# A change to a kernel

A Trainium2 kernel in Tile. Each change is traced through the code before it is run; then its result is given, and at the end why.

## The inputs

The reference program's inputs, by name, type and shape:

~~~text
L0_attn_x: float32 [4, 512, 128]
L0_attn_Wq: float32 [128, 128]
L0_attn_Wk: float32 [128, 128]
L0_attn_Wv: float32 [128, 128]
L0_attn_Wp: float32 [128, 128]
L0_attn_bp: float32 [128]
L0_attn_conv_w: float32 [128, 3]
L0_attn_conv_b: float32 [128]
L0_ffn_Wqkv: float32 [6, 128, 3072]
L0_ffn_q_scale: float32 [6, 64]
L0_ffn_k_scale: float32 [6, 64]
L0_ffn_Wo: float32 [6, 1024, 128]
L0_ffn_ln_g: float32 [6, 128]
L0_ffn_ln_b: float32 [6, 128]
L0_ffn_W1: float32 [6, 128, 682]
L0_ffn_b1: float32 [6, 682]
L0_ffn_W2: float32 [6, 341, 128]
L0_ffn_b2: float32 [6, 128]
L1_attn_Wq: float32 [128, 128]
L1_attn_Wk: float32 [128, 128]
L1_attn_Wv: float32 [128, 128]
L1_attn_Wo: float32 [128, 128]
L1_attn_alibi_slopes: float32 [16]
L1_attn_power: float32 [1]
L1_ffn_w_gate: int32 [384, 128]
L1_ffn_w_up: int32 [384, 128]
L1_ffn_w_down: int32 [128, 384]
~~~

## The kernel

This version passes the check below. Parts that the changes do not touch are left out, as marked.

~~~python
from contextlib import ExitStack
from itertools import cycle
import concourse.bass as bass
import concourse.tile as tile
from concourse import mybir
from concourse.masks import make_identity
from concourse._compat import with_exitstack
F32 = mybir.dt.float32
I32 = mybir.dt.int32
BF16 = mybir.dt.bfloat16
AF = mybir.ActivationFunctionType
ALU = mybir.AluOpType
AX = mybir.AxisListType
PSUM = bass.MemoryType.PSUM
P = 128
NB, S, D = 4, 512, 128
DEPTH = 6
H0, DH0 = 16, 64
INNER = H0 * DH0
DIN = int(D * 4 * 2 / 3)
HCH = ((0, 128), (128, 128), (256, DIN - 256))
WIN = 32
KW = 2 * WIN
H1, DH1 = 16, 8
VA = DH1 + 1
HID = 384
@with_exitstack
def sandwich(ctx: ExitStack, tc: tile.TileContext, a: dict, out: bass.AP):
    nc = tc.nc
    const = ctx.enter_context(tc.tile_pool(name="const", bufs=1))
    stream = ctx.enter_context(tc.tile_pool(name="stream", bufs=1))
    ident = const.tile([P, P], F32, name="ident")
    make_identity(nc, ident)
    mean_w = const.tile([P, P], F32, name="mean_w")
    nc.vector.memset(mean_w, 1.0 / D)
    eps = const.tile([P, 1], F32, name="eps")
    nc.vector.memset(eps, 1e-5)
    def load(pool, name, src, dtype=F32, **kw):
        t = pool.tile(list(src.shape), dtype, name=name, **kw)
        nc.sync.dma_start(out=t, in_=src)
        return t
    cent = load(const, "cent", a["cent"])
    x = [stream.tile([P, S], F32, name=f"x{b}") for b in range(NB)]
    for b in range(NB):
        nc.sync.dma_start(out=x[b], in_=a["x"][:, b * S : (b + 1) * S])
    SETS = {
# ... lines 47 to 49 left out
    NOSYNC = mybir.DependencyInfo(mybir.DependencyClass.NoSync, mybir.DependencyReason.DATA)
    phase = {"set": None, "load": None, "used": [], "kept": False}
    def table_act(out, in_, func, **kw):
        if SETS[func] != phase["set"]:
            load_set = nc.scalar.preload_act_table_set(SETS[func])
            for name in () if phase["kept"] else phase["used"]:
                tc.add_manual_dep(load_set.ins, name, NOSYNC, reason="table phase")
            phase.update(set=SETS[func], load=load_set.ins.name, used=[])
        done = nc.scalar.activation(out, in_, func, **kw)
        if not phase["kept"]:
            tc.add_manual_dep(done.ins, phase["load"], NOSYNC, reason="table phase")
        phase["used"].append(done.ins.name)
    def layernorm(work, mm, src, tag="ln_xc"):
        pm = mm.tile([P, S], F32, tag="mm", name="ln_pm")
        nc.tensor.matmul(pm, lhsT=mean_w, rhs=src, start=True, stop=True)
        xc = work.tile([P, S], F32, tag=tag, name="ln_xc")
        nc.vector.tensor_tensor(xc, src, pm, ALU.subtract)
        sd = work.tile([P, S], F32, tag="ln_sd", name="ln_sd")
        nc.scalar.activation(sd, xc, AF.Square)
        pv = mm.tile([P, S], F32, tag="mm", name="ln_pv")
        nc.tensor.matmul(pv, lhsT=mean_w, rhs=sd, start=True, stop=True)
        table_act(sd, pv, AF.Ln, bias=eps)
        table_act(sd, sd, AF.Exp, scale=-0.5)
        return xc, sd
    def add_normed(work, mm, xb, y, tag="ln_xc"):
        xc, r = layernorm(work, mm, y, tag)
        nc.vector.tensor_tensor(xc, xc, r, ALU.mult)
        nc.gpsimd.tensor_tensor(xb, xb, xc, ALU.add)
    stack = ctx.enter_context(ExitStack())
    cp = stack.enter_context(tc.tile_pool(name="f0c", bufs=1))
    wp = stack.enter_context(tc.tile_pool(name="f0w", bufs=2))
    ws = {}
    def loaded(i, n, src, **kw):
        ws[i][n] = load(wp, f"{n}_{i}", src, tag=n, **kw)
    def load_qkv(i, hf, n):
        if n == 0:
            ws.setdefault(i, {})["qkv", hf] = wp.tile(
                [P, 3 * S], F32, tag=f"wqkv{hf}", name=f"wqkv{hf}_{i}"
            )
        at = slice(n * S, (n + 1) * S)
        nc.sync.dma_start(out=ws[i]["qkv", hf][:, at], in_=a["f0_wqkv"][i, hf][:, at])
    def rotary(i, n):
        tab = ws[i][f"tab{n}"]
        nc.gpsimd.tensor_tensor(
            tab, tab, ws[i]["qks"][:, n].unsqueeze(1).unsqueeze(1).to_broadcast([P, 4, 2, DH0]),
            ALU.mult,
        )
    halves = (
        (slice(0, 64), slice(WIN, WIN + S)), (slice(64, P), slice(WIN + 1, WIN + S + 1))
    )
    cur = slice(WIN, WIN + S)
    z = [cp.tile([P, WIN + S + 1], F32, name=f"z{b}") for b in range(NB)]
    with tc.tile_pool(name="a0w", bufs=1) as awp, tc.tile_pool(name="a0", bufs=4) as work, \
            tc.tile_pool(name="a0mm", bufs=8, space=PSUM) as mm:
        wq = load(awp, "wq", a["a0_wq"])
        wkv = load(awp, "wkv", a["a0_wkv"])
        par = load(awp, "par", a["a0_par"])
        headmask = load(awp, "headmask", a["headmask"])
        wo = load(awp, "wo", a["a0_wp"])
        bp, cw, cb = par[:, 0:1], par[:, 1:4], par[:, 4:5]
        mask_f = load(awp, "mask_f", a["mask"])
        for hf in range(2):
            for n in range(3):
                load_qkv(0, hf, n)
        loaded(0, "qks", a["f0_qks"][0], bufs=1)
        for n in range(2):
            loaded(0, f"tab{n}", a["rot"][:, n])
            rotary(0, n)
        loaded(0, "wo", a["f0_wo"][0])
        for n in ("par", "w1", "w2"):
            loaded(0, n, a[f"f0_{n}"][0])
        mask = cp.tile([P, 2, 4 * KW], BF16, name="mask")
        nc.gpsimd.tensor_copy(mask, mask_f)
        identb = cp.tile([P, P], BF16, name="identb")
        nc.gpsimd.tensor_copy(identb, ident)
        mean_c = cp.tile([P, 1], F32, name="mean_c")
        nc.gpsimd.memset(mean_c, 1.0 / D)
        mhalf = cp.tile([P, 4], F32, name="mhalf")
        nc.gpsimd.memset(mhalf, -0.5)
        three = cp.tile([P, 1], F32, name="three")
        nc.gpsimd.memset(three, 3.0)
        for b in range(NB):
            nc.gpsimd.memset(z[b][:, 0 : WIN + 1], 0.0)
        def bank():
            return mm.tile([P, S], F32, tag="mm", name="pm")
        def tile_of(n, tag=None):
            return work.tile([P, S], F32, tag=tag or n, name=n)
        def spread(pc):
            sd = tile_of("sd")
            nc.scalar.activation(sd, pc, AF.Square)
            yield
            pv = bank()
            nc.tensor.matmul(pv, lhsT=mean_w, rhs=sd, start=True, stop=True)
            table_act(sd, pv, AF.Ln, bias=eps)
            table_act(sd, sd, AF.Exp, scale=-0.5)
            yield
            return sd
        def linear(b):
            for _ in range(2 * b):
                yield
            pc = bank()
            nc.tensor.matmul(pc, lhsT=cent, rhs=x[b], start=True, stop=True)
            r = yield from spread(pc)
            xn = tile_of("xn")
            nc.vector.tensor_tensor(xn, pc, r, ALU.mult)
# ... lines 155 to 157 left out
            for h in range(2):
                pk = bank().rearrange("p (t d) -> p t d", d=2 * D)
                for t in range(2):
# ... lines 161 to 163 left out
                    )
                pkv.append(pk)
            yield
            qT, kt = tile_of("qT"), work.tile([P, 4, D], F32, name="kt")
            eq, ek = tile_of("eq"), work.tile([P, 4, D], F32, name="ek")
            nc.vector.tensor_scalar_min(eq, pq, 0.0)
            table_act(eq, eq, AF.Exp)
            vt = work.tile([P, 4, D + 1], F32, name="vt")
# ... lines 172 to 193 left out
            kv = work.tile([P, D], F32, name="kv")
            nc.vector.tensor_tensor(kv, headmask, pst[:, 0:D], ALU.mult)
            ks = work.tile([P, D], F32, name="ks")
# ... lines 197 to 204 left out
            table_act(den, den, AF.Ln)
            table_act(den, den, AF.Exp, scale=-1.0)
            nc.vector.scalar_tensor_tensor(
                loc[:, 1:S], xn[:, 0 : S - 1], cw[:, 0:1], loc[:, 1:S], ALU.mult, ALU.add
# ... lines 209 to 217 left out
            nc.tensor.matmul(po, lhsT=wo, rhs=loc, start=True, stop=True)
            y = tile_of("y", "qT")
            nc.scalar.activation(y, po, AF.Identity, bias=bp)
            yield
            pc = bank()
            nc.tensor.matmul(pc, lhsT=cent, rhs=y, start=True, stop=True)
            r = yield from spread(pc)
            nc.vector.tensor_tensor(y, pc, r, ALU.mult)
            nc.vector.tensor_tensor(x[b], x[b], y, ALU.add)
            yield
            pc = bank()
            nc.tensor.matmul(pc, lhsT=cent, rhs=x[b], start=True, stop=True)
            r = yield from spread(pc)
            for rows, cols in halves:
                nc.vector.tensor_tensor(z[b][rows, cols], pc[rows, :], r[rows, :], ALU.mult)
        phase["kept"] = True
        with tc.manual_schedule():
            going = [linear(b) for b in range(NB)]
            while going:
                going = [g for g in going if next(g, going) is not going]
        phase["kept"] = False
    with tc.tile_pool(name="f0", bufs=2) as work, \
            tc.tile_pool(name="f0mm", bufs=4, space=PSUM) as mm, \
            tc.tile_pool(name="f0sc", bufs=1, space=PSUM) as scp, \
            tc.tile_pool(name="f0py", bufs=1, space=PSUM) as pyp, \
            tc.tile_pool(name="f0av", bufs=1, space=PSUM) as avp:
        steps = [(i, b, hf) for i in range(DEPTH) for b in range(NB) for hf in range(2)]
        LAST = 4 * len(steps)
        proj = {}
        def project(k, j):
            i, b, hf = steps[k]
            n, t = divmod(j, 4)
            if j == 0:
                proj[k] = {
                    "ss": work.tile([P, 2, 4, 8], F32, name="ss"), "r": {}, "sq": {}, "t12": {}
                }
            pp = mm.tile([P, S], F32, tag="mm", name="pp")
            nc.tensor.matmul(
                pp, lhsT=z[b][:, WIN + t * P : WIN + (t + 1) * P],
                rhs=ws[i]["qkv", hf][:, n * S : (n + 1) * S], start=True, stop=True,
            )
            proj[k]["pp"] = pp
        def rotate(k, j):
            i = steps[k][0]
            o, (n, t) = proj[k], divmod(j, 4)
            t12 = o["t12"][j] = work.tile([P, 2, 8, DH0], F32, name="t12")
            nc.vector.tensor_tensor(
                t12,
                o["pp"].rearrange("p (h d) -> p h d", d=DH0).unsqueeze(1)
                .to_broadcast([P, 2, 8, DH0]),
                ws[i][f"tab{n}"][:, t].unsqueeze(2).to_broadcast([P, 2, 8, DH0]),
                ALU.mult,
            )
            sq = o["sq"][j] = work.tile([P, S], F32, tag="ln_sd", name="sq")
            nc.scalar.activation(sq, o["pp"], AF.Square)
        def rotated(k, j):
            o, (n, t) = proj[k], divmod(j, 4)
            r = o["r"][j] = work.tile([P, 8, 2, 32], F32, tag="r", bufs=10, name="r")
            t12 = o["t12"].pop(j)
            t1 = t12[:, 0].rearrange("p h (s d) -> p h s d", d=32)
            t2 = t12[:, 1].rearrange("p h (s d) -> p h s d", d=32)
            nc.gpsimd.tensor_tensor(r, t1, t2[:, :, ::-1, :], ALU.add)
        def squared(k, j):
            o, (n, t) = proj[k], divmod(j, 4)
            nc.vector.tensor_reduce(
                o["ss"][:, n, t, :], o["sq"].pop(j).rearrange("p (h d) -> p h d", d=DH0), AX.X,
                ALU.add,
            )
        def norms(k):
            o = proj[k]
            rn = o["rn"] = work.tile([P, 2, 4, 8], F32, name="rn")
            table_act(rn, o["ss"], AF.Ln)
            table_act(rn, rn, AF.Exp, scale=-0.5)
        def refined(k):
            o, flat = proj[k], "p n t h -> p (n t h)"
            y, ss = o["rn"].rearrange(flat), o["ss"].rearrange(flat)
            tn = work.tile([P, 2 * 4 * 8], F32, name="tn")
            nc.gpsimd.tensor_tensor(tn, y, y, ALU.mult)
            nc.gpsimd.tensor_tensor(tn, tn, ss, ALU.mult)
            nc.gpsimd.tensor_tensor(tn, tn, three.to_broadcast([P, 2 * 4 * 8]), ALU.subtract)
            nc.gpsimd.tensor_tensor(tn, tn, mhalf[:, 0:1].to_broadcast([P, 2 * 4 * 8]), ALU.mult)
            nc.gpsimd.tensor_tensor(y, y, tn, ALU.mult)
        def normed(k, t):
            o = proj[k]
            v = o["r"][4 + t].rearrange("p h s d -> p h (s d)")
            nc.gpsimd.tensor_tensor(
                v, v, o["rn"][:, 1, t].unsqueeze(2).to_broadcast([P, 8, DH0]), ALU.mult
            )
        def turn_qk(k, j):
            o, (n, t) = proj[k], divmod(j, 4)
            if j == 0:
                o["qT"] = work.tile([P, 4, S], F32, name="qT")
            if j == 4:
                o["kT"] = work.tile([P, 4, WIN + S], F32, name="kT")
                nc.gpsimd.memset(o["kT"][:, :, 0:WIN], 0.0)
            flat = o["r"].pop(j).rearrange("p h s d -> p (h s d)")
            tp = mm.tile([P, 4, P], F32, tag="mm", name="tp")
            for p in range(4):
                nc.tensor.transpose(tp[:, p, :], flat[:, p * P : (p + 1) * P], ident)
            at = t * P + (WIN if n else 0)
            nc.scalar.copy(o["kT" if n else "qT"][:, :, at : at + P], tp)
        def value(k, t, copy):
            i, b, hf = steps[k]
            o = proj[k]
            if t == 0:
                o["vn"] = work.tile([P, 4, S], F32, name="vn")
            pv = mm.tile([P, S], F32, tag="mm", name="pv")
            nc.tensor.matmul(
                pv, lhsT=z[b][:, WIN + t * P : WIN + (t + 1) * P],
                rhs=ws[i]["qkv", hf][:, 2 * S :], start=True, stop=True,
            )
            copy(o["vn"][:, t, :], pv)
            if t == 3:
                vn = o["vn"]
                ve = work.tile([P, 4, S], F32, name="ve")
                nc.sync.dma_start(out=ve[0:96], in_=vn[0:96])
                nc.sync.dma_start(out=ve[96:P, 1:4], in_=vn[96:P, 0:3])
                nc.sync.dma_start(out=ve[96:P, 0], in_=vn[96:P, 3])
                o["vs"] = (ve, vn)
        def score(k, p):
            o = proj[k]
            sc = scp.tile([P, 2, S], F32, tag="sc", name="sc")
            scores = o["sc"] = sc[:, :, 0 : 4 * KW].rearrange("p e (j k) -> p e j k", k=KW)
            for w in range(4):
                for e in range(2):
                    rows = slice(64 * e, 64 * e + 64)
                    nc.tensor.matmul(
                        sc[32 * w : 32 * w + 32, e, 0 : 4 * KW],
                        lhsT=identb[rows, 64 * e : 64 * e + 32], rhs=mask[rows, int(w == 0)],
                        start=True, stop=False, skip_group_check=True,
                    )
            for j in range(4):
                for w in range(4):
                    q0 = j * P + w * WIN
                    for e in range(2):
                        rows = slice(64 * e, 64 * e + 64)
                        nc.tensor.matmul(
                            scores[32 * w : 32 * w + 32, e, j, :],
                            lhsT=o["qT"][rows, p, q0 : q0 + WIN],
                            rhs=o["kT"][rows, p, q0 : q0 + KW],
                            start=False, stop=True, skip_group_check=True,
                        )
            raw = sc[:, 0, 4 * KW : 4 * KW + 8].rearrange("p (e j) -> p e j", e=2)
            nc.vector.tensor_reduce(raw, scores, AX.X, ALU.max, negate=True)
            top = o["top"] = work.tile([P, 2, 4], F32, name="top")
            o["rq"] = o["rn"][:, 0, :, 2 * p : 2 * p + 2]
            nc.vector.tensor_tensor(top, raw, o["rq"].rearrange("p j e -> p e j"), ALU.mult)
            o["pr"] = work.tile([P, 2, 4, KW], F32, name="pr")
            o["den"] = work.tile([P, 2, 4], F32, name="den")
        def exponentials(k, e):
            o = proj[k]
            for j in range(4):
                table_act(
                    o["pr"][:, e, j, :], o["sc"][:, e, j, :], AF.Exp,
                    bias=o["top"][:, e, j : j + 1], scale=o["rq"][:, j, e : e + 1],
                    accum_out=o["den"][:, e, j : j + 1],
                )
        def normalise(k):
            o = proj[k]
            nc.vector.reciprocal(o["den"], o["den"])
            nc.gpsimd.tensor_tensor(
                o["pr"], o["pr"], o["den"].unsqueeze(3).to_broadcast([P, 2, 4, KW]), ALU.mult
            )
            return o["pr"]
        turns = []
        for n in range(3):
            t = cp.tile([P, 2, 2, 8, 32], F32, name=f"pT{n}")
            nc.vector.memset(t, 0.0)
            turns.append(t)
        turns = cycle(turns)
        def by_key(pr):
            blocks = work.tile([P, 2, 8, 32], F32, name="blocks")
            nc.vector.transpose(
                blocks.rearrange("p b n q -> p n b q"),
                pr.rearrange("p e j (b q) -> p (e j) b q", q=32),
            )
            pT = next(turns)
            for c in range(2):
                for half in range(2):
                    r = 64 * c + 32 * half
                    for b in range(2):
                        row = (r + 32 * b - 32) % P
                        nc.sync.dma_start(out=pT[row : row + 32, c, half], in_=blocks[r : r + 32, b])
            return pT
        def weighted(k, p, pT):
            vs = proj[k]["vs"]
            av = avp.tile([P, S], F32, name="av")
            for j in range(4):
                for c in range(2):
                    q0 = j * P + c * 64
                    for e in range(2):
                        nc.tensor.matmul(
                            av[64 * e : 64 * e + 64, q0 : q0 + 64],
                            lhsT=vs[c][:, j, (2 * p + e) * DH0 : (2 * p + e + 1) * DH0],
                            rhs=pT[:, c, :, 4 * e + j, :], start=True, stop=True,
                        )
            return av
        def output(i, c, t, py):
            nc.tensor.matmul(py, lhsT=ws[i]["wo"][:, c, :], rhs=t, start=(c == 0), stop=(c == 7))
        ff = {}
        LATE = (3, 4, 5, 6, 7, 7, 8, 9, 10, 11, 12, 13, 14)
        def ff_part(i, b, part):
            w, zb = ws[i], z[b]
            if part == 1:
                for rows, cols in halves:
                    nc.vector.tensor_tensor(
                        zb[rows, cols], zb[rows, cols], ff["py"][rows, :], ALU.add
                    )
            elif part == 2:
                pt = mm.tile([P, 4, P], F32, tag="mm", name="pt")
                for t in range(4):
                    nc.tensor.transpose(
                        pt[:, t, :], zb[:, WIN + t * P : WIN + (t + 1) * P], ident
                    )
                ff["xt"] = work.tile([P, 4, P], F32, tag="xt", bufs=1, name="xt")
                nc.scalar.copy(ff["xt"], pt)
            elif part == 3:
                st = work.tile([P, 4, 6], F32, tag="st", bufs=1, name="st")
                ff["mv"] = mv = work.tile([P, 4, 2], F32, tag="mv", bufs=1, name="mv")
                for t in range(4):
                    nc.vector.bn_stats(out=st[:, t, :], in_=ff["xt"][:, t, :])
                for t in range(4):
                    nc.vector.bn_aggr(out=mv[:, t, :], in_=st[:, t, :])
                rs = ff["rs"] = work.tile([P, 4], F32, name="rs")
                nc.vector.tensor_scalar_add(rs, mv[:, :, 1], 1e-5)
                nc.gpsimd.tensor_tensor(rs, rs, mhalf, ALU.pow)
            elif part == 4:
                xt, mean = ff["xt"], ff["mv"][:, :, 0:1]
                nc.gpsimd.tensor_tensor(xt, xt, mean.to_broadcast([P, 4, P]), ALU.subtract)
                rs = ff["rs"].unsqueeze(2)
                nc.gpsimd.tensor_tensor(xt, xt, rs.to_broadcast([P, 4, P]), ALU.mult)
            elif part == 5:
                px = mm.tile([P, 4, P], F32, tag="mm", name="px")
                for t in range(4):
                    nc.tensor.transpose(px[:, t, :], ff["xt"][:, t, :], ident)
                ff["xg"] = work.tile([P, S], F32, tag="xg", bufs=1, name="xg")
                nc.scalar.activation(
                    ff["xg"], px.rearrange("p t c -> p (t c)"), AF.Identity,
                    bias=w["par"][:, 5:6], scale=w["par"][:, 4:5],
                )
            elif part == 6:
                ff["gl"] = []
                for c, (h0, m) in enumerate(HCH):
                    pg = mm.tile([P, S], F32, tag="mm", name="pg")
                    nc.tensor.matmul(
                        pg[:m], lhsT=w["w1"][:, DIN + h0 : DIN + h0 + m], rhs=ff["xg"],
                        start=True, stop=True,
                    )
                    gl = work.tile([P, S], F32, tag="gl", bufs=3, name="gl")
                    table_act(gl[:m], pg[:m], AF.Gelu, bias=w["par"][:m, 10 + c : 11 + c])
                    ff["gl"].append(gl)
            elif part in (7, 8):
                for c in ((0,), (1, 2))[part - 7]:
                    h0, m = HCH[c]
                    pa = mm.tile([P, S], F32, tag="mm", name="pa")
                    nc.tensor.matmul(
                        pa[:m], lhsT=w["w1"][:, h0 : h0 + m], rhs=ff["xg"], start=True, stop=True
                    )
                    gl = ff["gl"][c]
                    nc.vector.scalar_tensor_tensor(
                        gl[:m], pa[:m], w["par"][:m, 7 + c : 8 + c], gl[:m], ALU.add, ALU.mult
                    )
            else:
                py = mm.tile([P, S], F32, tag="mm", name="py")
                for c, (_, m) in enumerate(HCH):
                    nc.tensor.matmul(
                        py, lhsT=w["w2"][:m, c, :], rhs=ff["gl"][c][:m, :],
                        start=(c == 0), stop=(c == 2),
                    )
# ... lines 487 to 492 left out
        def residual(b, part):
            if not res:
                t = wp.tile([P, 3 * S], F32, tag="wqkv0", name="res")
                res.update(y=t[:, 0:S], sd=t[:, S : 2 * S])
            y, sd = res["y"], res["sd"]
            if part == 1:
                for rows, cols in halves:
                    nc.gpsimd.tensor_copy(y[rows, :], z[b][rows, cols])
            elif part == 2:
                pc = mm.tile([P, S], F32, tag="mm", name="pc")
                nc.tensor.matmul(pc, lhsT=cent, rhs=y, start=True, stop=True)
                nc.scalar.activation(sd, pc, AF.Square)
                nc.vector.tensor_copy(y, pc)
            elif part == 3:
                pv = mm.tile([P, S], F32, tag="mm", name="pv")
                nc.tensor.matmul(pv, lhsT=mean_w, rhs=sd, start=True, stop=True)
                table_act(sd, pv, AF.Ln, bias=eps)
                table_act(sd, sd, AF.Exp, scale=-0.5)
            elif part == 4:
                nc.vector.tensor_tensor(y, y, sd, ALU.mult)
                nc.gpsimd.tensor_tensor(x[b], x[b], y, ALU.add)
        def inside(s, ahead):
            k, q = divmod(s + ahead, 4)
            return (k, q) if 0 <= k < len(steps) else None
        def parts(s, some):
            for part in some:
                g, left = divmod(s - LATE[part - 1], 8)
                if left or not 1 <= g <= DEPTH * NB:
                    continue
                if part < 10:
                    ff_part(*divmod(g - 1, NB), part)
                elif g > NB * (DEPTH - 1):
                    residual((g - 1) % NB, part - 9)
        fresh, by_keys = {}, {}
        def weights(i, at):
            if i > 0 and at == 9:
                loaded(i, "par", a["f0_par"][i])
                loaded(i, "w1", a["f0_w1"][i])
            elif i > 0 and at == 10:
                loaded(i, "w2", a["f0_w2"][i])
            if i + 1 == DEPTH:
                return
            i += 1
            if at in (5, 6, 7):
                load_qkv(i, 0, at - 5)
            elif at in (11, 13, 14):
                load_qkv(i, 1, (11, 13, 14).index(at))
            elif at == 15:
                loaded(i, "wo", a["f0_wo"][i])
            elif at == 17:
                loaded(i, "qks", a["f0_qks"][i], bufs=1)
                loaded(i, "tab0", a["rot"][:, 0])
            elif at == 18:
                loaded(i, "tab1", a["rot"][:, 1])
            elif at in (19, 20):
                rotary(i, at - 19)
        phase["kept"] = True
        with tc.manual_schedule():
            for s in range(-8, LAST + LATE[-1] + 1):
                here, rot, before, turn, val = (inside(s, n) for n in (0, 8, 7, 4, 2))
                fold = turn if turn and turn[1] == 0 else None
                scale = turn if turn and turn[1] < 2 else None
                copy = nc.scalar.copy
                if s % 8 == LATE[5] % 8 and LATE[5] < s:
                    copy = nc.vector.tensor_copy
                if here:
                    score(*here)
                parts(s, (2, 5, 7, 8, 9))
                if rot:
                    project(rot[0], 2 * rot[1])
                if here:
                    exponentials(here[0], 0)
                if fold:
                    squared(before[0], 2 * before[1] + 1)
                    ss = proj[fold[0]]["ss"]
                    nc.vector.tensor_scalar_max(ss, ss, 1e-24)
                if rot:
                    rotate(rot[0], 2 * rot[1])
                if before and not fold:
                    squared(before[0], 2 * before[1] + 1)
                if turn:
                    turn_qk(turn[0], 2 * turn[1])
                if fold:
                    norms(fold[0])
                back = inside(s, -4)
                if back:
                    i, b, hf = steps[back[0]]
                    c = 4 * hf + back[1]
                    if c == 0:
                        ff["py"] = pyp.tile([P, S], F32, name="py")
                    output(i, c, attn, ff["py"])
                if s - 1 in fresh:
                    by_keys[s - 1] = by_key(fresh.pop(s - 1))
                parts(s, (1, 3))
                if rot:
                    squared(rot[0], 2 * rot[1])
                    rotated(rot[0], 2 * rot[1])
                if fold:
                    refined(fold[0])
                parts(s, (4,))
                if rot:
                    project(rot[0], 2 * rot[1] + 1)
                if here:
                    exponentials(here[0], 1)
                if turn:
                    turn_qk(turn[0], 2 * turn[1] + 1)
                back = inside(s, -3)
                if back:
                    av = weighted(*back, by_keys.pop(s - 3))
                if rot:
                    rotate(rot[0], 2 * rot[1] + 1)
                if back:
                    attn = work.tile([P, S], F32, tag="attn", name="attn")
                    copy(attn, av)
                if val:
                    value(*val, copy)
                if rot:
                    rotated(rot[0], 2 * rot[1] + 1)
                if here:
                    fresh[s] = normalise(here[0])
                if scale:
                    normed(scale[0], 2 * scale[1])
                    normed(scale[0], 2 * scale[1] + 1)
                parts(s, (6, 10, 11, 12, 13))
                if here:
                    weights(*divmod(s, 32))
        phase["kept"] = False
    stack.close()
    with tc.tile_pool(name="f1w", bufs=1) as gp, tc.tile_pool(name="a1w", bufs=1) as wp, \
            tc.tile_pool(name="a1", bufs=2) as work, \
            tc.tile_pool(name="a1s", bufs=3, space=PSUM) as sp, \
            tc.tile_pool(name="a1o", bufs=2, space=PSUM) as op:
        wqk = load(wp, "wqk", a["a1_wqk"])
        wv = load(wp, "wv", a["a1_wv"])
        far = load(work, "far", a["far"], tag="la", bufs=3)
        par = load(wp, "par", a["a1_par"])
        tri = load(work, "tri", a["tri"], tag="la", bufs=3)
        selden = load(wp, "selden", a["selden"])
        wo = load(wp, "wo", a["a1_wo"])
        ws = []
        for n in ("wg", "wu", "wd"):
            raw = load(work, f"{n}_int", a[f"f1_{n}"], I32, tag="raw", bufs=1)
            t = gp.tile([P, HID], F32, name=n)
            nc.gpsimd.tensor_scalar(t, raw, 1.0 / 127.0, None, ALU.mult)
            ws.append(t)
        wg, wu, wd = ws
        power = par[:, 8:9]
        scale = 1.0 / DH1**0.5 * 16.0
        two = wp.tile([P, 1], F32, name="two")
        nc.vector.memset(two, 2.0)
        one = wp.tile([P, 1], F32, name="one")
        nc.vector.memset(one, 1.0)
        tiny = wp.tile([P, 1], F32, name="tiny")
        nc.vector.memset(tiny, 1e-6)
        vas = []
        for n in range(2):
            va = wp.tile([P, 4, H1, 32], F32, name=f"va{n}")
# ... lines 650 to 652 left out
        mp = wp.tile([P, 1], F32, name="mp")
        nc.vector.memset(mp, 10000.0)
        table_act(mp, mp, AF.Ln, bias=two, scale=2.0)
        nc.vector.tensor_scalar(mp, mp, -1.0, None, ALU.mult)
        table_act(mp, mp, AF.Exp, scale=power)
        masked = wp.tile([P, S], F32, name="masked")
        nc.vector.tensor_scalar(masked, tri, mp, None, ALU.mult)
        ext = []
        for n in range(2):
            e = wp.tile([P, 4, S], F32, name=f"ext{n}")
# ... lines 663 to 667 left out
        def bank(name):
            return sp.tile([P, 2, S], F32, tag="sc", name=name)[:, 0]
        def centred(src, xc, sd):
            pc = bank("pc")
            nc.tensor.matmul(pc, lhsT=cent, rhs=src, start=True, stop=True)
            nc.vector.tensor_copy(xc, pc)
            nc.scalar.activation(sd, xc, AF.Square)
        def spread(sd):
            pv = bank("pvar")
            nc.tensor.matmul(pv, lhsT=mean_w, rhs=sd, start=True, stop=True)
            table_act(sd, pv, AF.Ln, bias=eps)
            table_act(sd, sd, AF.Exp, scale=-0.5)
        def scaled(xc, sd):
            nc.vector.tensor_tensor(xc, xc, sd, ALU.mult)
        PARTS = (
# ... lines 683 to 689 left out
        def projected(o, n, g2):
            if g2 == 0:
                o["qk", n] = work.tile([P, 4, S], F32, tag=f"qk{n}", name="qk")
            t = o["qk", n]
            pq = sp.tile([P, 2, S], F32, tag="sc", name="pq")
# ... lines 695 to 705 left out
        def value(o, va):
            pv = bank("pv")
            for k in range(4):
                nc.tensor.matmul(
                    pv[:, k * P : (k + 1) * P], lhsT=o["xn"][:, k * P : (k + 1) * P], rhs=wv,
                    start=True, stop=True,
                )
            for k in range(4):
                nc.vector.tensor_copy(
                    va[:, k, :, 0:DH1],
                    pv[:, k * P : (k + 1) * P].rearrange("p (h d) -> p h d", d=DH1),
                )
            o["va"] = va
        def scores(o, q, i):
            la = work.tile([P, 4, S], F32, tag="la", bufs=3, name="la")
            lb = work.tile([P, 4, S], F32, tag="lb", bufs=6, name="lb")
            pss = [sp.tile([P, 2, S], F32, tag="sc", name="ps") for _ in range(2)]
# ... lines 723 to 738 left out
        def logs(la, lb):
            table_act(la, la, AF.Ln, bias=two, scale=2.0)
            table_act(lb, lb, AF.Ln, bias=one, scale=2.0)
            nc.gpsimd.tensor_tensor(lb, lb, la, ALU.subtract)
        def powers(lb, i):
            table_act(lb, lb, AF.Exp, scale=power)
            for _, _, _, at in PARTS[i]:
                d = lb[:, :, at : at + P]
                nc.gpsimd.affine_select(
                    out=d, in_=d, pattern=[[0, 4], [1, P]], compare_op=ALU.is_ge,
                    fill=0.0, base=0, channel_multiplier=-1,
                )
        def values(o, q, i, lb):
            for g, k, _, at in PARTS[i]:
                if ("po", 2 * q + g) not in o:
                    po = o["po", 2 * q + g] = op.tile([P, S], F32, tag="po", name="po")
# ... lines 755 to 770 left out
        def divided(o, g, piece):
            if piece == 0:
                o["os", g] = work.tile([P, S], F32, tag="os", name="os")
                nc.vector.tensor_copy(o["os", g], o.pop(("po", g)))
            elif piece == 1:
                pd = bank("pd")
                nc.tensor.matmul(pd, lhsT=selden, rhs=o["os", g], start=True, stop=True)
                rd = o["rd", g] = work.tile([P, S], F32, tag="rd", name="rd")
                table_act(rd, pd, AF.Ln, bias=tiny)
                table_act(rd, rd, AF.Exp, scale=-1.0)
            else:
                on = o["on", g] = work.tile([P, S], F32, tag="on", bufs=5, name="on")
                nc.gpsimd.tensor_tensor(on, o.pop(("os", g)), o.pop(("rd", g)), ALU.mult)
        def extras(b, r):
            o = batches[b]
            if r == -10:
                o["xn"] = work.tile([P, S], F32, name="xn")
                o["sd"] = work.tile([P, S], F32, tag="sd", bufs=3, name="sd")
# ... lines 789 to 801 left out
            if r == 17:
# ... lines 803 to 807 left out
                o["y"] = work.tile([P, S], F32, name="y")
                nc.vector.tensor_copy(o["y"], py)
            elif r == 18:
                o["sd"] = work.tile([P, S], F32, tag="sd", bufs=3, name="sd")
# ... lines 812 to 817 left out
            elif r == 21:
                o["xg"] = gp.tile([P, S], F32, name=f"xg{b}")
                o["sd"] = work.tile([P, S], F32, tag="sd", bufs=3, name="sd")
# ... lines 821 to 826 left out
        tiles = {}
        phase["kept"] = True
        with tc.manual_schedule():
# ... lines 830 to 842 left out
            def summed(b, hs, y):
                py = op.tile([P, S], F32, tag="po", name="py")
                for c in range(3):
                    nc.tensor.matmul(
                        py, lhsT=wd[:, c * P : (c + 1) * P], rhs=hs[:, c],
                        start=(c == 0), stop=(c == 2),
                    )
                nc.vector.tensor_copy(y, py)
            def inner(b):
                o = batches[b]
                o["hs"] = hs = work.tile([P, 4, S], F32, tag="lb", bufs=6, name="hs")
                for c in range(3):
                    pgu = sp.tile([P, 2, S], F32, tag="sc", name="pgu")
                    for n, wt in enumerate((wg, wu)):
                        nc.tensor.matmul(
                            pgu[:, n], lhsT=wt[:, c * P : (c + 1) * P], rhs=o["xg"],
                            start=True, stop=True,
                        )
                    table_act(hs[:, c], pgu[:, 0], AF.Silu)
                    nc.vector.tensor_tensor(hs[:, c], hs[:, c], pgu[:, 1], ALU.mult)
            def squares(b):
                o = batches[b]
                pc = sp.tile([P, 2, S], F32, tag="sc", name="pc")
                nc.tensor.matmul(pc[:, 0], lhsT=cent, rhs=o["xg"], start=True, stop=True)
                o["sd"] = work.tile([P, S], F32, tag="on", bufs=5, name="sd")
                nc.scalar.activation(o["sd"], pc[:, 0], AF.Square)
                nc.vector.tensor_copy(o["xg"], pc[:, 0])
            def added(b):
                o = batches[b]
                pv = sp.tile([P, 2, S], F32, tag="sc", name="pvar")
                nc.tensor.matmul(pv[:, 0], lhsT=mean_w, rhs=o["sd"], start=True, stop=True)
                table_act(o["sd"], pv[:, 0], AF.Ln, bias=eps)
                table_act(o["sd"], o["sd"], AF.Exp, scale=-0.5)
                nc.vector.tensor_tensor(o["xg"], o["xg"], o["sd"], ALU.mult)
                nc.vector.tensor_tensor(x[b], x[b], o["xg"], ALU.add)
                nc.sync.dma_start(out=out[:, b * S : (b + 1) * S], in_=x[b])
# ... lines 879 to 888 left out
def constants():
    import numpy as np
    f = np.float32
    half = np.arange(0, DH0, 2, dtype=f)
# ... lines 893 to 896 left out
    scale = base[None, :] ** ((t - f(S // 2)) / f(WIN // 2))[:, None]
    inv = f(1.0) / scale
    cos, sin = np.cos(freqs), np.sin(freqs)
    rot = np.stack(
        [
            np.stack([np.concatenate([cos, cos], 1) * np.tile(m, 2),
                      np.concatenate([sin, -sin], 1) * np.tile(m, 2)], 1)
# ... lines 904 to 907 left out
    rot = rot.reshape(4, P, 2, 2, DH0).transpose(1, 2, 0, 3, 4)
    p = np.arange(P)
    key = np.arange(KW) - WIN
    back = (p % 64)[:, None] - key[None, :]
# ... lines 912 to 946 left out
    par = np.zeros((DEPTH, P, 13), f)
    par[:, :, 4], par[:, :, 5], par[:, :, 6] = i["L0_ffn_ln_g"], i["L0_ffn_ln_b"], i["L0_ffn_b2"]
    w2 = np.zeros((DEPTH, P, 3, D), f)
# ... lines 950 to 963 left out
    par = np.ones((4, 32, 9), f)
# ... lines 965 to 973 left out
def kernel(**inputs):
# ... lines 975 to 981 left out
    for name, v in host.items():
        v = np.ascontiguousarray(v)
        arrays[f"in_{name}"] = v
        args[name] = nc.dram_tensor(
            f"in_{name}", v.shape, mybir.dt.from_np(v.dtype), kind="ExternalInput"
        ).ap()
    out = nc.dram_tensor("out_0", (D, NB * S), F32, kind="ExternalOutput").ap()
# ... lines 989 to 994 left out
~~~

## The check

Each version is built for the chip and then run in the instruction-level simulator with its race detector on. The run must end, and the outputs must be finite and agree with the reference within bounds. A version can fail by a data race, a semaphore race, a deadlock, NaN or inf, wrong values, a read of memory that it has not written, or a refusal by the build. The simulator fills memory that was never written with NaN and refuses most reads of bytes that still belong to an earlier tile. Tile gives a tile its slot at its first write; tiles of one tag take their slots in the order in which the code first writes them, while other ready work may be reordered; a deadlock over slots is found when the kernel is built.

## Change 1, to the kernel above

~~~diff
--- before.py
+++ after.py
@@ -1,5 +1,4 @@
 from contextlib import ExitStack
-from itertools import cycle
 import concourse.bass as bass
 import concourse.tile as tile
 from concourse import mybir
@@ -117,17 +116,17 @@
             rotary(0, n)
         loaded(0, "wo", a["f0_wo"][0])
         for n in ("par", "w1", "w2"):
-            loaded(0, n, a[f"f0_{n}"][0])
+            loaded(0, n, a[f"f0_{n}"][0], bufs=2 if n == "par" else 1)
         mask = cp.tile([P, 2, 4 * KW], BF16, name="mask")
         nc.gpsimd.tensor_copy(mask, mask_f)
         identb = cp.tile([P, P], BF16, name="identb")
         nc.gpsimd.tensor_copy(identb, ident)
-        mean_c = cp.tile([P, 1], F32, name="mean_c")
-        nc.gpsimd.memset(mean_c, 1.0 / D)
         mhalf = cp.tile([P, 4], F32, name="mhalf")
         nc.gpsimd.memset(mhalf, -0.5)
         three = cp.tile([P, 1], F32, name="three")
         nc.gpsimd.memset(three, 3.0)
+        minus = cp.tile([P, 1], F32, name="minus")
+        nc.gpsimd.memset(minus, -1.0)
         for b in range(NB):
             nc.gpsimd.memset(z[b][:, 0 : WIN + 1], 0.0)
         def bank():
@@ -272,7 +271,9 @@
             nc.scalar.activation(sq, o["pp"], AF.Square)
         def rotated(k, j):
             o, (n, t) = proj[k], divmod(j, 4)
-            r = o["r"][j] = work.tile([P, 8, 2, 32], F32, tag="r", bufs=10, name="r")
+            r = o["r"][j] = work.tile(
+                [P, 8, 2, 32], F32, tag=("rq", "rk")[n], bufs=(4, 6)[n], name="r"
+            )
             t12 = o["t12"].pop(j)
             t1 = t12[:, 0].rearrange("p h (s d) -> p h s d", d=32)
             t2 = t12[:, 1].rearrange("p h (s d) -> p h s d", d=32)
@@ -285,7 +286,7 @@
             )
         def norms(k):
             o = proj[k]
-            rn = o["rn"] = work.tile([P, 2, 4, 8], F32, name="rn")
+            rn = o["rn"] = work.tile([P, 2, 4, 8], F32, bufs=3, name="rn")
             table_act(rn, o["ss"], AF.Ln)
             table_act(rn, rn, AF.Exp, scale=-0.5)
         def refined(k):
@@ -303,19 +304,34 @@
             nc.gpsimd.tensor_tensor(
                 v, v, o["rn"][:, 1, t].unsqueeze(2).to_broadcast([P, 8, DH0]), ALU.mult
             )
-        def turn_qk(k, j):
-            o, (n, t) = proj[k], divmod(j, 4)
-            if j == 0:
-                o["qT"] = work.tile([P, 4, S], F32, name="qT")
-            if j == 4:
+        def turn_k(k, t):
+            o = proj[k]
+            if t == 0:
                 o["kT"] = work.tile([P, 4, WIN + S], F32, name="kT")
                 nc.gpsimd.memset(o["kT"][:, :, 0:WIN], 0.0)
-            flat = o["r"].pop(j).rearrange("p h s d -> p (h s d)")
+            flat = o["r"].pop(4 + t).rearrange("p h s d -> p (h s d)")
             tp = mm.tile([P, 4, P], F32, tag="mm", name="tp")
             for p in range(4):
                 nc.tensor.transpose(tp[:, p, :], flat[:, p * P : (p + 1) * P], ident)
-            at = t * P + (WIN if n else 0)
-            nc.scalar.copy(o["kT" if n else "qT"][:, :, at : at + P], tp)
+            nc.scalar.copy(o["kT"][:, :, WIN + t * P : WIN + (t + 1) * P], tp)
+        def flip_q(k, t):
+            o = proj[k]
+            if t == 0:
+                o["qb"] = work.tile([P, 4, 4, 4, 32], F32, name="qb")
+            nc.vector.transpose(
+                o["qb"][:, :, :, t, :].rearrange("p f a q -> p a f q"),
+                o["r"].pop(t).rearrange("p h s d -> p (h s) d").rearrange(
+                    "p (a f) d -> p a f d", f=4
+                ),
+            )
+        def place_q(k, n):
+            o = proj[k]
+            if n == 0:
+                o["qT"] = work.tile([P, 4, 4, 4, 32], F32, name="qT")
+            for f in range(4):
+                nc.sync.dma_start(
+                    out=o["qT"][32 * f : 32 * f + 32, n], in_=o["qb"][32 * n : 32 * n + 32, f]
+                )
         def value(k, t, copy):
             i, b, hf = steps[k]
             o = proj[k]
@@ -330,9 +346,9 @@
             if t == 3:
                 vn = o["vn"]
                 ve = work.tile([P, 4, S], F32, name="ve")
-                nc.sync.dma_start(out=ve[0:96], in_=vn[0:96])
-                nc.sync.dma_start(out=ve[96:P, 1:4], in_=vn[96:P, 0:3])
-                nc.sync.dma_start(out=ve[96:P, 0], in_=vn[96:P, 3])
+                nc.sync.dma_start(out=ve[32:P], in_=vn[0:96])
+                nc.sync.dma_start(out=ve[0:32, 1:4], in_=vn[96:P, 0:3])
+                nc.sync.dma_start(out=ve[0:32, 0], in_=vn[96:P, 3])
                 o["vs"] = (ve, vn)
         def score(k, p):
             o = proj[k]
@@ -353,7 +369,7 @@
                         rows = slice(64 * e, 64 * e + 64)
                         nc.tensor.matmul(
                             scores[32 * w : 32 * w + 32, e, j, :],
-                            lhsT=o["qT"][rows, p, q0 : q0 + WIN],
+                            lhsT=o["qT"][rows, w, p, j, :],
                             rhs=o["kT"][rows, p, q0 : q0 + KW],
                             start=False, stop=True, skip_group_check=True,
                         )
@@ -379,39 +395,34 @@
                 o["pr"], o["pr"], o["den"].unsqueeze(3).to_broadcast([P, 2, 4, KW]), ALU.mult
             )
             return o["pr"]
-        turns = []
-        for n in range(3):
-            t = cp.tile([P, 2, 2, 8, 32], F32, name=f"pT{n}")
-            nc.vector.memset(t, 0.0)
-            turns.append(t)
-        turns = cycle(turns)
         def by_key(pr):
             blocks = work.tile([P, 2, 8, 32], F32, name="blocks")
             nc.vector.transpose(
                 blocks.rearrange("p b n q -> p n b q"),
                 pr.rearrange("p e j (b q) -> p (e j) b q", q=32),
             )
-            pT = next(turns)
-            for c in range(2):
-                for half in range(2):
-                    r = 64 * c + 32 * half
-                    for b in range(2):
-                        row = (r + 32 * b - 32) % P
-                        nc.sync.dma_start(out=pT[row : row + 32, c, half], in_=blocks[r : r + 32, b])
-            return pT
-        def weighted(k, p, pT):
-            vs = proj[k]["vs"]
-            av = avp.tile([P, S], F32, name="av")
+            pT = work.tile([P, 2, 8, 32], F32, bufs=3, name="pT")
+            for h in (0, 64):
+                even, odd = slice(h, h + 32), slice(h + 32, h + 64)
+                nc.sync.dma_start(out=pT[odd, 0], in_=blocks[even, 1])
+                nc.sync.dma_start(out=pT[even, 1], in_=blocks[odd, 0])
+            return pT, blocks
+        def in_place(pT, blocks):
+            for h in (0, 64):
+                even, odd = slice(h, h + 32), slice(h + 32, h + 64)
+                nc.gpsimd.tensor_copy(pT[even, 0], blocks[even, 0])
+                nc.gpsimd.tensor_copy(pT[odd, 1], blocks[odd, 1])
+        def weighted(k, p, pT, h, av):
+            vs, rows = proj[k]["vs"], slice(64 * h, 64 * h + 64)
             for j in range(4):
                 for c in range(2):
-                    q0 = j * P + c * 64
+                    q0 = 256 * h + 64 * j + 32 * c
                     for e in range(2):
                         nc.tensor.matmul(
-                            av[64 * e : 64 * e + 64, q0 : q0 + 64],
-                            lhsT=vs[c][:, j, (2 * p + e) * DH0 : (2 * p + e + 1) * DH0],
-                            rhs=pT[:, c, :, 4 * e + j, :], start=True, stop=True,
+                            av[64 * e : 64 * e + 64, q0 : q0 + 32],
+                            lhsT=vs[c][rows, j, (2 * p + e) * DH0 : (2 * p + e + 1) * DH0],
+                            rhs=pT[rows, c, 4 * e + j, :], start=True, stop=True,
                         )
-            return av
         def output(i, c, t, py):
             nc.tensor.matmul(py, lhsT=ws[i]["wo"][:, c, :], rhs=t, start=(c == 0), stop=(c == 7))
         ff = {}
@@ -441,11 +452,15 @@
                 rs = ff["rs"] = work.tile([P, 4], F32, name="rs")
                 nc.vector.tensor_scalar_add(rs, mv[:, :, 1], 1e-5)
                 nc.gpsimd.tensor_tensor(rs, rs, mhalf, ALU.pow)
+                off = ff["off"] = work.tile([P, 4], F32, tag="off", bufs=1, name="off")
+                nc.gpsimd.tensor_tensor(off, mv[:, :, 0], rs, ALU.mult)
+                nc.gpsimd.tensor_tensor(off, off, minus.to_broadcast([P, 4]), ALU.mult)
             elif part == 4:
-                xt, mean = ff["xt"], ff["mv"][:, :, 0:1]
-                nc.gpsimd.tensor_tensor(xt, xt, mean.to_broadcast([P, 4, P]), ALU.subtract)
-                rs = ff["rs"].unsqueeze(2)
-                nc.gpsimd.tensor_tensor(xt, xt, rs.to_broadcast([P, 4, P]), ALU.mult)
+                for t in range(4):
+                    nc.scalar.activation(
+                        ff["xt"][:, t, :], ff["xt"][:, t, :], AF.Identity,
+                        bias=ff["off"][:, t : t + 1], scale=ff["rs"][:, t : t + 1],
+                    )
             elif part == 5:
                 px = mm.tile([P, 4, P], F32, tag="mm", name="px")
                 for t in range(4):
@@ -525,11 +540,11 @@
                     residual((g - 1) % NB, part - 9)
         fresh, by_keys = {}, {}
         def weights(i, at):
-            if i > 0 and at == 9:
+            if i > 0 and at == 10:
                 loaded(i, "par", a["f0_par"][i])
-                loaded(i, "w1", a["f0_w1"][i])
-            elif i > 0 and at == 10:
-                loaded(i, "w2", a["f0_w2"][i])
+                loaded(i, "w1", a["f0_w1"][i], bufs=1)
+            elif i > 0 and at == 12:
+                loaded(i, "w2", a["f0_w2"][i], bufs=1)
             if i + 1 == DEPTH:
                 return
             i += 1
@@ -548,13 +563,15 @@
                 rotary(i, at - 19)
         phase["kept"] = True
         with tc.manual_schedule():
-            for s in range(-8, LAST + LATE[-1] + 1):
-                here, rot, before, turn, val = (inside(s, n) for n in (0, 8, 7, 4, 2))
-                fold = turn if turn and turn[1] == 0 else None
-                scale = turn if turn and turn[1] < 2 else None
+            for s in range(-10, LAST + LATE[-1] + 1):
+                here, rot, before, flip = (inside(s, n) for n in (0, 10, 9, 9))
+                fold, turn, val = (inside(s, n) for n in (6, 5, 2))
+                first = fold and fold[1] == 0
                 copy = nc.scalar.copy
                 if s % 8 == LATE[5] % 8 and LATE[5] < s:
                     copy = nc.vector.tensor_copy
+                if turn:
+                    place_q(*turn)
                 if here:
                     score(*here)
                 parts(s, (2, 5, 7, 8, 9))
@@ -562,17 +579,17 @@
                     project(rot[0], 2 * rot[1])
                 if here:
                     exponentials(here[0], 0)
-                if fold:
+                if first:
                     squared(before[0], 2 * before[1] + 1)
                     ss = proj[fold[0]]["ss"]
                     nc.vector.tensor_scalar_max(ss, ss, 1e-24)
                 if rot:
                     rotate(rot[0], 2 * rot[1])
-                if before and not fold:
+                if before and not first:
                     squared(before[0], 2 * before[1] + 1)
                 if turn:
-                    turn_qk(turn[0], 2 * turn[1])
-                if fold:
+                    turn_k(*turn)
+                if first:
                     norms(fold[0])
                 back = inside(s, -4)
                 if back:
@@ -587,32 +604,39 @@
                 if rot:
                     squared(rot[0], 2 * rot[1])
                     rotated(rot[0], 2 * rot[1])
-                if fold:
+                if first:
                     refined(fold[0])
+                if s - 1 in by_keys:
+                    in_place(*by_keys[s - 1])
                 parts(s, (4,))
                 if rot:
                     project(rot[0], 2 * rot[1] + 1)
                 if here:
                     exponentials(here[0], 1)
-                if turn:
-                    turn_qk(turn[0], 2 * turn[1] + 1)
                 back = inside(s, -3)
                 if back:
-                    av = weighted(*back, by_keys.pop(s - 3))
+                    pT, _ = by_keys.pop(s - 3)
+                    av = avp.tile([P, S], F32, name="av")
+                    weighted(*back, pT, 0, av)
                 if rot:
                     rotate(rot[0], 2 * rot[1] + 1)
-                if back:
-                    attn = work.tile([P, S], F32, tag="attn", name="attn")
-                    copy(attn, av)
                 if val:
                     value(*val, copy)
+                if back:
+                    weighted(*back, pT, 1, av)
+                    attn = work.tile([P, S], F32, tag="attn", name="attn")
+                    copy(
+                        attn.rearrange("p (j h c) -> p j h c", j=4, h=2),
+                        av.rearrange("p (h j c) -> p j h c", j=4, h=2),
+                    )
+                if flip:
+                    flip_q(*flip)
                 if rot:
                     rotated(rot[0], 2 * rot[1] + 1)
                 if here:
                     fresh[s] = normalise(here[0])
-                if scale:
-                    normed(scale[0], 2 * scale[1])
-                    normed(scale[0], 2 * scale[1] + 1)
+                if fold:
+                    normed(*fold)
                 parts(s, (6, 10, 11, 12, 13))
                 if here:
                     weights(*divmod(s, 32))
~~~

### Trace

1. Hunks in order.
- `cycle` import and `turns` removed.
- `w1`, `w2` get `bufs=1`; `par` stays at 2.
- `mean_c` removed, `minus` added.
- Tag `r` (10 slots) split into `rq` (4) and `rk` (6); `rn` gets 3.
- `turn_qk` becomes `turn_k`, `flip_q` (VectorE transpose into `qb`) and `place_q` (DMA into `qT`).
- `ve` is shifted by 32 partitions.
- `score` reads the new `qT` layout.
- `by_key`, `in_place`, `weighted` rebuilt; `av` is written from partitions 0:64 and 64:128 of the operands.
- `off` added; part 4 moves to ScalarE.
- Weight loads move to `at` 10 and 12.
- Loop offsets change; the `attn` copy is permuted.

2. Space, per partition. Removed: three `pT` of 4096 B (12288) and one slot each of `w1` (682×4 = 2728) and `w2` (1536). Added: `qb` 2×8192 = 16384, `pT` 3×2048 = 6144, `rn` 256, `off` and `minus` 64. Net about +6.3 KiB. The total also needs the shapes of `qks`, `rot` and `wo`; it is not formed here. `mean_c` has no printed use.

3. Timing of step k. `rot`: j = 2q, 2q+1 at s = 4k−10+q. `flip`: t at s = 4k−9+t. `fold`: 4k−6+t. `turn`: 4k−5+t. `val`: 4k−2+t. `score`: 4k+p. For k = 0, `project` starts at s = −10 and `before` at s = −10 is `inside` of −1, None. At `first` (s = 4k−6), `before` = (k, 3), so `squared(k, 7)` runs, and `sq[7]` was written at 4k−7. `norms` therefore sees all eight sums. `normed(k, t)` at 4k−6+t precedes `turn_k(k, t)` at 4k−5+t.

4. Slots `rq`: r0, r1 at 4k−10, r2, r3 at 4k−9; popped at 4k−9 to 4k−6. Next step's r0 is written at 4k−6 (old r0 freed at 4k−9), its r3 at 4k−5 (old r3 freed at 4k−6). Four suffice. Slots `rk`: r4, r5 at 4k−8, r6, r7 at 4k−7; popped at 4k−5 to 4k−2. At 4k−4 the next r4, r5 join r6, r7, with old r5 popped earlier in that s. At 4k−3 the next r6, r7 arrive after old r6 is popped: five live of six. `rn` lives from 4k−6 to 4k+3; the tile of k+2 comes at 4k+2, three live, matching `bufs=3`.

5. `qb` is written 4k−9..4k−6 and read 4k−5..4k−2; the tile of k+2 starts at 4k−1. `qT` and `kT` start at 4k−5 and are last read at 4k+3. The tile of k+2 starts at 4k+3, while `score(k, 3)` is in that same s. For `kT`, `score` is written before `turn_k`. For `qT`, `place_q(*turn)` is written before `score(*here)`: the DMA on the sync queue needs the slot that `score(k, 3)` releases. Does `score(k, 3)` need anything behind it on that queue? Its inputs `qT`, `kT` were complete at 4k−2; its bank `sc` waits for `exponentials` of s−1; TensorE work ahead of it comes from s−1 or earlier. Later sync DMAs (`by_key` of s) feed `weighted` at s+2. No cycle of waits appears on the printed lines. How `manual_schedule` treats a first write placed ahead of the releasing read is not printed; a slot deadlock stays possible here, not shown.

6. Layout of `qT`. Input column 32·(4a+f)+d with a = head pair; partition block n holds tokens 32n..32n+31. The 32×32 block transpose gives `qb[32n+d, f, a, t, q]`. `place_q` puts it at `qT[32f+d, n, a, t, q]`, so partition = feature within the pair, and `qT[rows, w, p, j, :]` is tokens 128j+32w.. as before. All n, f are written before `score`.

7. `pT` and `ve`. `blocks[32w+key, b, n, q]`. For c = 0 (w even): `pT[even, 0]` = previous window (b = 0, `in_place`), `pT[odd, 0]` = own window (DMA). `ve[32:P] = vn[0:96]` gives rows h·64..+32 the tokens of window w−1 and the next 32 rows window w; `ve[0:32, 1:4]` takes the previous tile's last window, and `ve[0:32, 0]` is finite data under masked probabilities. For c = 1 (w odd): `pT[even, 1] = blocks[odd, 0]`, `pT[odd, 1] = blocks[odd, 1]`, matching `vn` rows. All four quarters are written at s+1, before the read at s+3; three slots cover that. `av` column 256h+64j+32c maps to token 128j+64h+32c through the permuted copy. The values agree.

8. Part 3 and 4: `xt·rs + (−mean·rs)` equals the old formula; `off` is written in part 3, one s before part 4, and both are fp32 `[P,1]` slices. Weights: the last reader of `w1[i−1]` is part 8 for g = 4i at s = 32i+9, load at 32i+10. The last reader of `w2[i−1]` is part 9 at 32i+10, load at 32i+12. First uses of the new ones: part 5 at 32i+15. `wqkv0` for i+1 loads at 32i+5..7, first `project` at 32i+22. Single slots hold.

9. The bank of `av`. `avp.tile([P, S], F32)` is 512 fp32, one bank. Before the change `lhsT=vs[c][:, ...]` spanned all 128 partitions: one row tile. Now `rows = slice(64*h, 64*h+64)`: h = 0 uses row tile 0, h = 1 row tile 64. Both write `av[64e:64e+64, ...]`, so h = 0 (columns 0..255) and h = 1 (columns 256..511) land in the same bank and the same quadrants. The Trainium skill, page "PSUM — Partial Sum Buffer", states that different row tiles cannot access one bank at once, that software must synchronise them, and that such writes into one bank × quadrant raise the collision even though addresses differ. Tile gives two TensorE instructions queue order only, and that is not enough across row tiles. `score` shows the contrast: its two row tiles `e` write `sc[:, e]`, separate banks.

10. What lies between `weighted(..., 0, av)` and `weighted(..., 1, av)`? `rotate` is VectorE and ScalarE. `value` puts one full-array matmul into an `mm` bank when `val` exists. The Trainium skill, page "TensorE: Matmul & The Clock Gate", states that matmuls start and end in program order but that one matmul's drain overlaps the next one's fill; the spacer is no semaphore wait on completion of h = 0. Its wait for an `mm` slot concerns other tiles. First trip s = 3: `val` = `inside` of 5 = (1, 1), spacer present. LAST = 4·48 = 192. `back` exists up to s = 194; `val` needs s+2 ≤ 191, so s ≤ 189. At s = 190..194 the last h = 0 matmul (j = 3, c = 1, e = 1) is followed directly by the first h = 1 matmul, with no TensorE instruction and no wait between them, on one bank; its e = 1 partner follows next in the same quadrants. This is an unordered pair of row-tile writes to one PSUM bank.

11. Weighing. Values, written-before-read and most slots close. Space (step 2) and the `qT` slot (step 5) could stop the build first, but neither is shown by printed lines. The bank conflict on `av` follows from the printed code on every schedule, at the latest from s = 190 where the spacer is missing. The forecast is a PSUM bank conflict reported as a race.

Verdict before the run: it fails with a data race (chance of passing: 22 in 100).

### Result

The version failed with a data race.

~~~text
PsumBankConflict: PSUM bank conflict (core 0): PE WRITE(av_1175) and the earlier PE WRITE(av_1175) both use PSUM bank 7, partitions 0-31, and nothing orders them: the earlier instruction is PE instruction #348 and engine PE is only synchronized with PE instructions through #279. PSUM collision: two Tensor Engine matmuls from different row tiles (stationary operands at SBUF partitions 0 and 64, tiling mode 64x64) write the same PSUM bank quadrant (partitions 0-63 and 0-63) without ordering. The PE array runs different row tiles of one tiling mode concurrently; on trn2 this is NRT error 1004 (PSUM_COLLISION) at 4 or more fp32 columns per matmul and silently wrong sums at 1-2 columns.
Prior Instruction I-1190 :  PE Matmult out=[dt.float32@av_1175_set+224:[[512, 64], [1, 32]]] in=[dt.float32@pT_938_set+352:[[512, 64], [1, 32]], dt.float32@vn_735_set+1536:[[2048, 64], [1, 64]]] start_tensor_calc=True stop_tensor_calc=True tile_size=(64, 64) tile_position=(0, 0) 
Current Instruction I-1199 :  PE Matmult wait:S[DMAHW6_49]>=112 out=[dt.float32@av_1175_set+256:[[512, 64], [1, 32]]] in=[dt.float32@pT_938_set+32768:[[512, 64], [1, 32]], dt.float32@ve_963_set+131072:[[2048, 64], [1, 64]]] start_tensor_calc=True stop_tensor_calc=True tile_size=(64, 64) tile_position=(64, 0) 
~~~

## Trying a fix

Step 9 found it: the two `PE WRITE(av_1175)` in bank 7 are `h = 0` (operands at partition 0, `av+224`) and `h = 1` (partition 64, `av+256`). Both use mode 64x64, with PE synchronized only through #279, before #348. Each row tile needs its own bank, as in `score`; `mm` must cede one.

~~~diff
--- before.py
+++ after.py
@@ -237,5 +237,5 @@
         phase["kept"] = False
     with tc.tile_pool(name="f0", bufs=2) as work, \
-            tc.tile_pool(name="f0mm", bufs=4, space=PSUM) as mm, \
+            tc.tile_pool(name="f0mm", bufs=3, space=PSUM) as mm, \
             tc.tile_pool(name="f0sc", bufs=1, space=PSUM) as scp, \
             tc.tile_pool(name="f0py", bufs=1, space=PSUM) as pyp, \
@@ -417,8 +417,8 @@
             for j in range(4):
                 for c in range(2):
-                    q0 = 256 * h + 64 * j + 32 * c
+                    q0 = 64 * j + 32 * c
                     for e in range(2):
                         nc.tensor.matmul(
-                            av[64 * e : 64 * e + 64, q0 : q0 + 32],
+                            av[64 * e : 64 * e + 64, h, q0 : q0 + 32],
                             lhsT=vs[c][rows, j, (2 * p + e) * DH0 : (2 * p + e + 1) * DH0],
                             rhs=pT[rows, c, 4 * e + j, :], start=True, stop=True,
@@ -617,5 +617,5 @@
                 if back:
                     pT, _ = by_keys.pop(s - 3)
-                    av = avp.tile([P, S], F32, name="av")
+                    av = avp.tile([P, 2, S], F32, name="av")
                     weighted(*back, pT, 0, av)
                 if rot:
@@ -628,5 +628,5 @@
                     copy(
                         attn.rearrange("p (j h c) -> p j h c", j=4, h=2),
-                        av.rearrange("p (h j c) -> p j h c", j=4, h=2),
+                        av[:, :, 0:256].rearrange("p h (j c) -> p j h c", j=4),
                     )
                 if flip:
~~~

Index `h` is now both row tile and bank, so the pair no longer shares a quadrant. The next `av` waits for the copy out. PSUM totals 3 + 2 + 1 + 2 = 8 banks. Each printed `mm` tile is read before the next is written, so three slots should not deadlock; part 9's reader is left out. The copy keeps its token order. A later fault hidden by this early stop is the main risk. Chance of passing: 85 in 100.

The patched version passed the check.

The pass confirms that separate banks for the row tiles remove the conflict, and that three `mm` slots suffice; the patched version was not run on a chip. It cures the fault and keeps both halves and the `value` matmul between them, giving up one `mm` buffer. "Each row tile needs its own bank" is too strict: an awaited copy between the halves could also order them. "Each printed `mm` tile" rightly leaves part 9 open.

## Why change 1 failed

The rule comes from the Trainium skill, page "PSUM — Partial Sum Buffer": different row tiles must not write one bank quadrant unsynchronised, whatever their columns. The original `weighted` used all 128 operand partitions, which is one row tile, so queue order was enough.

By that page, overlapping 32-column writes raise error 1004 on a chip (not run).

The trace in hindsight. Step 9 decided it, and it holds. Step 2 has a slip: its own terms sum to +6296 B, about 6.1 KiB and not 6.3 KiB; nothing rested on it. Step 10 rested its certainty on s = 190..194; the message names the e = 0 pair, likely at s = 3 with the `value` matmul between, which supports its remark that this matmul is no wait. Its "no wait between them" for s = 190..194 is too strong: in the message the first h = 1 matmul waits on `DMAHW6_49`, and on every trip that matmul reads `pT` rows which a DMA of their own fills, so a wait is likely there too. Such a wait orders the matmul after a DMA, not after the h = 0 matmuls, so the conclusion stands. Step 2 did not form the space total, and step 5 left a `qT` slot deadlock open. The failing version built and ran, which settles the space doubt, and the patched version keeps `place_q` ahead of `score` and passes, which settles the other. No second fault showed.

To carry over. When a change slices matmul operands so that they start at different partitions (0 and 64), check that no two row tiles of one tiling mode write the same quadrant of one PSUM bank without a wait or an explicit drain that orders the later write after the earlier one has completed. A bank for each row tile is the simple way to meet this. For the race detector, disjoint columns, or another matmul written in between, do not order the writes.
